# A change to a kernel

A Trainium2 kernel in raw Bass. Each change is traced through the code before it is run; then its result is given, and at the end why.

## The inputs

From the reference program:

~~~python
kernel_name = 'mk_recurrent_d1_jaxref_r4_6749d9'
~~~

The reference program's inputs, by name, type and shape:

~~~text
L0_attn_x: float32 [8, 512, 512]
L0_attn_Wq: float32 [512, 512]
L0_attn_bq: float32 [512]
L0_attn_Wk: float32 [512, 512]
L0_attn_bk: float32 [512]
L0_attn_Wv: float32 [512, 512]
L0_attn_bv: float32 [512]
L0_attn_Wo: float32 [512, 512]
L0_attn_bo: float32 [512]
L0_ffn_SU_ug: float32 [512]
L0_ffn_SU_dp: float32 [2048]
L0_ffn_Wscale_ug: float32 [4096]
L0_ffn_Wscale_dp: float32 [512]
L0_ffn_W_up: float32 [2048, 512]
L0_ffn_W_gate: float32 [2048, 512]
L0_ffn_W_down: float32 [512, 2048]
~~~

## The kernel

This version passes the check below. Parts that the changes do not touch are left out, as marked.

~~~python
from contextlib import ExitStack
import concourse.bass as bass
from concourse import mybir
F32 = mybir.dt.float32
F16 = mybir.dt.float16
BF16 = mybir.dt.bfloat16
I32 = mybir.dt.int32
ALU = mybir.AluOpType
ACT = mybir.ActivationFunctionType
AX_X = mybir.AxisListType.X
REDUCE_MAX = bass.bass_isa.ReduceOp.max
P = 128
CHUNKS, T, D = 8, 512, 512
F = 2048
HEAD_DIM = D // 16
KB = D // P
TB = T // P
NI = F // P
EPS = 1e-5
PAIRS = CHUNKS // 2
FP = NI // 2
QKV_GROUPS = 6
GROUPS = QKV_GROUPS + 2 * FP
LOADS = GROUPS + 2 * (KB + 1)
RING = (1, 2, 3, 4, 0)
X_SCALE = 256.0
TOP, TOP_SUM = 14, 12
# ... lines 28 to 33 stand in the diff
K, V, Q, O = range(4)
IS_GATE, IS_UP = 3, 4
GATE, UP = 0, 1
HI, LO = 0, 1
B11, B21, B22, T1, T2, T3, T4 = range(7)
B12 = T1
# ... lines 40 to 45 stand in the diff
PLAIN_BANKS = (0, 1, 2, 3, 4)
FOLD_BANK, DOWN_FOLD_BANK = (5, 6), 7
# ... lines 48 to 55 stand in the diff
ON_ACT = (K, Q, IS_GATE)
def tiles_before(p, g):
# ... lines 58 to 63 stand in the diff
    return (4 if slot_of(p, n) in (3, 4) else 0) + (LOADS * (p - 1) + n) // len(RING) + 1
def build(nc, x, wk_t, wv_t, wq_t, wo_t, ug_t, down_t, vecs, rows, su_in, ident_in, hada_in, out):
    scr_g = nc.dram_tensor("scr_g", (GROUPS, P, 4096), F16, kind="Internal").ap()
    scr_f = nc.dram_tensor("scr_f", (2 * FP, P, 1024), F32, kind="Internal").ap()
    scr_d = nc.dram_tensor("scr_d", (KB, P, 4096), F16, kind="Internal").ap()
    scr_o = nc.dram_tensor("scr_o", (P, 4096), F16, kind="Internal").ap()
    with ExitStack() as ctx_stack:
        def sb(name, shape, dt=F32):
            return ctx_stack.enter_context(nc.sbuf_tensor(name, shape, dt))
        def sem(name):
            return ctx_stack.enter_context(nc.semaphore(name))
# ... lines 75 to 78 left out
        xops = sb("xops", [P, 2, 2, 7, 512], F16)
        work = sb("work", [P, 14, 512])
        x_ln, t_sums, b12 = work[:, 0:8, :], work[:, 8:12, :], work[:, 12, :]
# ... lines 82 to 88 left out
        ident, hada = sb("ident", [P, P]), sb("hada", [P, P])
        vec = sb("vec", [P, VECS])
        raw_attn = [ctx[:, 0:4, :], ctx[:, 5:9, :], x_res[:, :, :]]
        raw_o = x_res[:, :, :]
        fly = x_res[:, :, :].rearrange("p a n -> p (a n)").rearrange("p (m k n) -> p m k n", m=2, k=KB)
        su_row = hsu[:, 1, :, :]
# ... lines 95 to 99 left out
            return (s_f if q % 4 < 2 else gate_g)[:, q % 2, :]
        amax = sb("amax", [P, 12])
# ... lines 102 to 108 stand in the diff
        s_attn, i_attn = sb("s_attn", [P, 4]), sb("i_attn", [P, 4])
        bv_in = sb("bv_in", [P, KB])
        s_ug, i_ug = sb("s_ug", [P, 2]), sb("i_ug", [P, 2])
        su2, bound = sb("su2", [P, 1]), sb("bound", [P, NI])
        s_h, i_h = sb("s_h", [P, NI]), sb("i_h", [P, NI])
# ... lines 114 to 123 left out
        bank = [ctx_stack.enter_context(nc.psum_tensor(f"bank{i}", [P, 512], F32)) for i in range(8)]
        ident_loaded, vec_loaded, hada_loaded = sem("ident_loaded"), sem("vec_loaded"), sem("hada_loaded")
        su_loaded, rows_loaded = sem("su_loaded"), sem("rows_loaded")
        x_first_loaded = [sem(f"x_first_loaded{t}") for t in range(2 * TB)]
        x_ln_loaded = [sem(f"x_ln_loaded{c}") for c in range(2)]
        attn_raw_loaded = [sem(f"attn_raw_loaded{m}") for m in range(4)]
        ug_loaded = [sem(f"ug_loaded{i}") for i in range(FP)]
# ... lines 131 to 135 left out
        s_loaded, s_stored = sem("s_loaded"), sem("s_stored")
        o_stored = sem("o_stored")
# ... lines 138 to 147 stand in the diff
        attn_hi, ug_hi, piece_made = sem("attn_hi"), sem("ug_hi"), sem("piece_made")
        s_summed, s_hi, s_made = sem("s_summed"), sem("s_hi"), sem("s_made")
        d_squared, d_bounded, d_flown = sem("d_squared"), sem("d_bounded"), sem("d_flown")
# ... lines 151 to 153 left out
        var_ready, rstd_ready, xn_ready, xp_done = sem("var_ready"), sem("rstd_ready"), sem("xn_ready"), sem("xp_done")
        b12_copied, x_hi, t_made = sem("b12_copied"), sem("x_hi"), sem("t_made")
        x_read, x_ready = sem("x_read"), sem("x_ready")
# ... lines 157 to 191 left out
        def attn_rows(w, fp):
            return w.rearrange("p k (r f n) -> p f k r n", r=2, f=2)[:, fp, :, :, :]
# ... lines 194 to 199 left out
        def wait_taken(eng, p, g, j):
            kind = kind_of(g)
            if kind in ON_ACT:
                eng.wait_ge(act_tiles, tiles_before(p, g) + j + 1)
            elif kind == V:
                eng.wait_ge(kv_made, 8 * p + 4 * (g // 3) + j + 1)
            else:
                eng.wait_ge(h_made, 32 * p + 4 * ((g - QKV_GROUPS) // 2) + j + 1)
# ... lines 208 to 228 left out
        def _(sp):
# ... lines 230 to 237 left out
            def load_down(e):
                if e == 0:
                    sp.wait_ge(attn_squared, 3)
                else:
                    sp.wait_ge(d_made, e)
                sp.dma_start(raw_down(e), down_t[e, :, :, :]).then_inc(d_loaded[e], 16)
            def store_down(e):
                sp.wait_ge(d_made, e + 1)
                for q in range(KB):
                    dst = scr_d[q, :, :].rearrange("p (a n) -> p a n", n=512)[:, :, e * P:(e + 1) * P]
                    src = made_down(e)[:, KB * q:KB * q + KB, :, :].rearrange("p k s n -> p (k s) n")
                    sp.dma_start(dst, src).then_inc(d_stored[e], 16)
# ... lines 250 to 295 left out
            for t in range(2 * TB):
                sp.dma_start(x_ln[:, t, :], x[t // TB, (t % TB) * P:(t % TB + 1) * P, :]) \
                    .then_inc(x_first_loaded[t], 16)
                if t == TB - 1:
                    sp.dma_start(ident[:, :], ident_in).then_inc(ident_loaded, 16)
            for m, w in ((K, wk_t), (V, wv_t), (Q, wq_t)):
                sp.dma_start(raw_attn[m], w).then_inc(attn_raw_loaded[m], 16)
                if m == K:
                    sp.dma_start(vec[:, :], vecs).then_inc(vec_loaded, 16)
            sp.dma_start(hada[:, :], hada_in).then_inc(hada_loaded, 16)
            sp.dma_start(su_row, su_in.partition_broadcast(P)).then_inc(su_loaded, 16)
            sp.dma_start(row[:, :, :], rows.partition_broadcast(P)).then_inc(rows_loaded, 16)
            for i in range(FP):
                sp.dma_start(raw_ug[:, i, :, :, :], ug_t[i, :, :, :, :]).then_inc(ug_loaded[i], 16)
            load_down(0)
            for n in range(GROUPS):
                if n >= QKV_GROUPS:
# ... lines 313 to 321 stand in the diff
            store_down(3)
# ... lines 323 to 344 left out
            for t in range(TB):
                sp.wait_ge(out_stored[t], 16 * CHUNKS)
# ... lines 347 to 380 stand in the diff
                if n < QKV_GROUPS:
                    m, fp = n % 3, n // 3
                    w = attn_rows((wk_t, wv_t, wq_t)[m], fp)
                    for k in range(KB):
                        pool.dma_start(s_raw[:, k, :, :], w[:, k, :, :]).then_inc(s_loaded, 16)
                else:
                    for q in (2 * (n - QKV_GROUPS), 2 * (n - QKV_GROUPS) + 1):
                        pool.wait_ge(stage_stored[q % 4], 16 * (q // 4 + 1))
                    pool.dma_start(s_raw.rearrange("p k r n -> p (k r n)"), scr_f[n - QKV_GROUPS, :, :]) \
# ... lines 390 to 392 left out
                pool.dma_start(scr_g[n, :, 2048:4096], half_slot(5)).then_inc(s_stored, 16)
# ... lines 394 to 416 stand in the diff
                    ctx_max_of(0)
                if n == S_EARLY:
                    rstd_of(1)
            for p in range(1, PAIRS):
                if p > 1:
                    rstd_of(p)
                ctx_max_of(p)
        @block.scalar
        def _(act):
            def square_attn(m):
                act.wait_ge(attn_raw_loaded[m], 16)
                if m:
# ... lines 429 to 439 stand in the diff
                if not kk:
# ... lines 441 to 447 left out
                act.activation(b12, bank[R_BANK[2]][:, :], ACT.Copy).then_inc(b12_copied, 1)
                for b, r in ((B11, 0), (B21, 1), (B22, 3)):
                    act.activation(xops[:, kk, HI, b, :], bank[R_BANK[r]][:, :], ACT.Copy).then_inc(x_hi, 1)
            def t_high(p, kk):
                n = 2 * p + kk
                act.wait_ge(t_made, 4 * (n - 2) + 4)
                act.activation(xops[:, kk, HI, T1:T4 + 1, :], t_sums, ACT.Copy).then_inc(x_hi, 1)
# ... lines 455 to 458 left out
            def attn_high(n):
                m = n % 3
                act.wait_ge(attn_scaled, m + 1)
                wait_half_slot(n)
                act.activation(first_piece(n)[:, HI, :, :, :], attn_rows(raw_attn[m], n // 3), ACT.Copy,
                               scale=s_attn[:, m:m + 1]).then_inc(attn_hi, 1)
            def square(i):
                act.wait_ge(ug_loaded[i], 16)
                if i >= 2:
                    act.wait_ge(normed, i - 1)
                act.activation(squares(i), raw_ug[:, i, :, :, :].rearrange("p m k n -> p (m k n)"), ACT.Square) \
                    .then_inc(squared, 1)
# ... lines 471 to 493 left out
            def square_down(e):
                act.wait_ge(d_loaded[e], 16)
                if e:
                    act.wait_ge(d_stored[e - 1], 64)
                act.activation(fly_down(e).rearrange("p k n -> p (k n)").bitcast(BF16)[:, 0:2048],
                               raw_down(e).rearrange("p k n -> p (k n)"), ACT.Square,
                               accum_out=amax[:, M_DOWN + e:M_DOWN + e + 1]).then_inc(d_squared, 1)
            def down_high(e):
                for a in range(2):
                    act.wait_ge(d_scaled, 4 * e + 2 * a + 2)
                    if not a:
                        act.wait_ge(d_folded, 4 * e + 4)
                    act.activation(made_down(e)[:, 8 * a:8 * a + 8, HI, :], fly_down(e)[:, 8 * a:8 * a + 8, :],
                                   ACT.Copy).then_inc(d_hi, 1)
# ... lines 508 to 538 left out
            def hidden_high(p, g, j):
# ... lines 540 to 543 left out
                act.activation(h[:, i, TILE_OF[j], HI, :], tile(g, j), ACT.Copy).then_inc(h_hi, 1)
            def take(p, g, j):
# ... lines 546 to 548 left out
                elif kind == IS_GATE:
                    take_gate(p, g, j)
                elif kind == IS_UP:
                    hidden_high(p, g, j)
            def late_high(n):
# ... lines 554 to 575 stand in the diff
                if g:
# ... lines 577 to 582 left out
            def silu_outs(c):
                for t in range(TB):
                    act.wait_ge(z_ready, 4 * c + t + 1)
# ... lines 586 to 596 stand in the diff
            late_high(4 * GROUPS - 2)
            late_high(4 * GROUPS - 1)
            s_high(S_EARLY)
# ... lines 600 to 614 stand in the diff
                    group(p, g)
                take(p, GROUPS - 1, 2)
                take(p, GROUPS - 1, 3)
                if p < PAIRS - 1:
# ... lines 619 to 626 left out
        def _(dve):
            class Chain:
                def __init__(self, counter):
                    self.counter, self.n = counter, 0
                def after(self, ins):
                    self.n += 1
                    ins.then_inc(self.counter, 1)
                    dve.wait_ge(self.counter, self.n)
            prep = Chain(prep_step)
            def pow2(src, factor, scale, inverse, top=TOP, least=TINY):
                t = pw[:, 0:src.free_size()]
                prep.after(dve.tensor_scalar(t, src, factor, None, ALU.mult))
                prep.after(dve.tensor_scalar(t.bitcast(I32), t.bitcast(I32), EXPONENT, None, ALU.bitwise_and))
                prep.after(dve.tensor_scalar(inverse.bitcast(I32), t.bitcast(I32), float(least << 23),
# ... lines 641 to 646 stand in the diff
                for t in range(2 * TB):
                    if p == 0:
                        dve.wait_ge(x_first_loaded[t], 16)
                    elif t % TB == 0:
                        dve.wait_ge(x_ln_loaded[t // TB], 16 * p)
                    last = dve.bn_stats(stats[:, t, :], x_ln[:, t, :])
                prep.after(last)
                for t in range(2 * TB):
                    last = dve.bn_aggr(mean_var[:, t, :], stats[:, t, :])
                prep.after(last)
                dve.tensor_scalar(var_eps[:, :], mean_var[:, :, 1], EPS, None, ALU.add).then_inc(var_ready, 1)
            def normalise(p):
                dve.wait_ge(rstd_ready, p + 1)
                prep.after(dve.tensor_scalar(rstd[:, :], rstd[:, :], X_SCALE, None, ALU.mult))
# ... lines 661 to 673 stand in the diff
                r = [bank[b][:, :] for b in R_BANK]
                dve.wait_ge(b12_copied, n - 1)
                dve.wait_ge(x_hi, 4 * n + 1)
                if kk:
                    dve.wait_ge(x_ready, n)
                dve.tensor_tensor(t_sums[:, 0, :], b12, r[0], ALU.subtract).then_inc(t_made, 1)
                dve.tensor_tensor(xops[:, kk, LO, B11, :], r[0], xops[:, kk, HI, B11, :], ALU.subtract)
                dve.wait_ge(x_hi, 4 * n + 3)
                dve.tensor_tensor(t_sums[:, 2, :], r[3], b12, ALU.subtract).then_inc(t_made, 1)
                dve.wait_ge(t_made, m + 1)
                dve.tensor_tensor(t_sums[:, 1, :], r[3], t_sums[:, 0, :], ALU.subtract).then_inc(t_made, 1)
                dve.tensor_tensor(xops[:, kk, LO, B21, :], r[1], xops[:, kk, HI, B21, :], ALU.subtract)
                dve.wait_ge(t_made, m + 3)
                dve.tensor_tensor(t_sums[:, 3, :], r[1], t_sums[:, 1, :], ALU.subtract).then_inc(t_made, 1)
# ... lines 688 to 775 left out
            def split_ctx(p, n):
                at = ctx_s(n)
                if n:
                    dve.wait_ge(ctx_split, 8 * p + n)
                prep.after(dve.tensor_scalar(at[:, HI, :], ctx_f(n), s_c[:, 0:1], None, ALU.mult))
                dve.scalar_tensor_tensor(at[:, LO, :], ctx_f(n), s_c[:, 0:1], at[:, HI, :],
# ... lines 782 to 788 stand in the diff
                    prep.after(dve.tensor_scalar(bv_in[:, :], vec[:, BV:BV + KB], s_attn[:, V:V + 1], X_SCALE,
                                                 ALU.mult, ALU.mult))
                dve.sem_inc(attn_scaled, 1)
            def attn_low(n):
# ... lines 793 to 802 stand in the diff
                dve.wait_ge(ug_hi, q + 1)
                last = dve.tensor_tensor(at[:, LO, :], stage(q), at[:, HI, :], ALU.subtract)
                if second:
                    last.then_inc(piece_made, 1)
            def s_sums(n):
                a11, a12, a21, a22 = (s_raw[:, k:k + 2, r, :] for r in range(2) for k in (0, 2))
                dve.wait_ge(s_loaded, 64 * (n + 1) if n < QKV_GROUPS else 64 * QKV_GROUPS + 16 * (n - QKV_GROUPS + 1))
                if n:
                    dve.wait_ge(s_made, n)
                prep.after(dve.tensor_tensor(s_sum[:, S1, :, :], a21, a22, ALU.add))
                dve.tensor_tensor(s_sum[:, S3, :, :], a11, a21, ALU.subtract)
                prep.after(dve.tensor_tensor(s_sum[:, S2, :, :], s_sum[:, S1, :, :], a11, ALU.subtract))
                dve.tensor_tensor(s_sum[:, S4, :, :], a12, s_sum[:, S2, :, :], ALU.subtract).then_inc(s_summed, 1)
            def s_low(n):
                src = s_sum.rearrange("p o k n -> p (o k n)")
                dve.wait_ge(s_hi, n + 1)
                if n < QKV_GROUPS:
                    m = n % 3
                    last = dve.scalar_tensor_tensor(s_out[:, LO, :], src, s_attn[:, m:m + 1], s_out[:, HI, :],
                                                    ALU.mult, ALU.subtract)
                else:
                    last = dve.tensor_tensor(s_out[:, LO, :], src, s_out[:, HI, :], ALU.subtract)
                last.then_inc(s_made, 1)
            def read_norms():
# ... lines 827 to 846 stand in the diff
                dve.scalar_tensor_tensor(hsu[:, UP, :, :], su_row, s_ug[:, UP:UP + 1], every,
                                         ALU.mult, ALU.mult).then_inc(hsu_ready, 1)
            def scale_hidden():
                prep.after(dve.tensor_tensor(su2[:, :], amax_all[:, M_SU:M_SU + 1], amax_all[:, M_SU:M_SU + 1],
# ... lines 851 to 869 left out
            def fly_rows(i, level):
# ... lines 871 to 886 left out
                else:
                    last.then_inc(flown, 1)
            def fly_down_level(e, level):
                raw, mid = raw_down(e), fly_down(e)
                if level == 0:
                    dve.wait_ge(d_squared, e + 1)
                last = butterfly(*((mid, raw) if level % 2 else (raw, mid)), 1 << level)
                if level < 3:
                    prep.after(last)
                else:
# ... lines 897 to 907 stand in the diff
                                             F ** -0.5, ALU.mult, ALU.mult))
            def take_down(e, j):
                dve.wait_ge(d_folded, 4 * e + j + 1)
                src = bank[DOWN_FOLD_BANK][:, :].rearrange("p (k n) -> p k n", k=KB)
                dve.tensor_tensor(fly_down(e)[:, KB * j:KB * j + KB, :], src,
                                  coef_e[:, KB * j:KB * j + KB].unsqueeze(2).to_broadcast([P, KB, P]),
                                  ALU.mult).then_inc(d_scaled, 1)
            def down_low(e):
                for a in range(2):
                    ks = slice(8 * a, 8 * a + 8)
                    dve.wait_ge(d_hi, 2 * e + a + 1)
                    dve.wait_ge(d_scaled, 4 * e + 2 * a + 2)
                    last = dve.tensor_tensor(made_down(e)[:, ks, LO, :], fly_down(e)[:, ks, :],
                                             made_down(e)[:, ks, HI, :], ALU.subtract)
                last.then_inc(d_made, 1)
# ... lines 923 to 939 left out
            def out_scale():
                prep.after(dve.tensor_scalar(o_out[:, :], i_c[:, :], o_in[:, 0:1], None, ALU.mult))
            def outputs(c):
                if c == 0:
                    for s in range(4):
                        dve.wait_ge(stage_stored[s], 16 * FP)
                gate_argument(c, 0)
                gate_argument(c, 1)
                for t in range(TB):
                    dve.wait_ge(o_done, 4 * c + t + 1)
                    dve.scalar_tensor_tensor(s_f[:, t % 2, :], bank[R_BANK[t]][:, :], o_out[:, 0:1], bo_row,
                                             ALU.mult, ALU.add).then_inc(o_read, 1)
# ... lines 952 to 954 left out
                    if t + 2 < TB:
                        gate_argument(c, t + 2)
                    dve.wait_ge(x_res_loaded[t], 16 * (c + 1))
                    dve.tensor_tensor(x_res[:, t, :], x_res[:, t, :], s_f[:, t % 2, :], ALU.add) \
# ... lines 959 to 999 stand in the diff
                    elif part == 3:
                        s_low(g - S_FROM)
# ... lines 1002 to 1031 left out
                hidden_low(p, GROUPS - 1, 2)
                hidden_low(p, GROUPS - 1, 3)
# ... lines 1034 to 1045 stand in the diff
            for j in range(4):
                hidden_low(0, GROUPS - 1, j)
            ctx_absmax(0)
            s_sums(S_EARLY)
            o_scale()
            ctx_scale(0)
            s_low(S_EARLY)
            for n in range(4):
# ... lines 1054 to 1079 stand in the diff
                    group(p, g)
                last_sums(p)
                ctx_absmax(p)
                if p < PAIRS - 1:
# ... lines 1084 to 1098 left out
        def _(pe):
            def plain_tile(g, j, kks):
                at, r, c = first_piece(g), ROW_OF[j], CHUNK_OF[j]
                terms = [(kk, dh, s, xs) for kk in kks for dh in range(2) for s, xs in ((HI, HI), (HI, LO), (LO, HI))]
                for n, (kk, dh, s, xs) in enumerate(terms):
                    mm = pe.matmul(plain_bank(g, j)[:, :], at[:, s, 2 * dh + kk, r, :],
                                   xops[:, kk, xs, PLAIN_B[dh][c], :],
                                   start=(n == 0 and kks[0] == 0), stop=(n == len(terms) - 1 and kks[-1] == 1))
                if kks[-1] == 1:
                    mm.then_inc(plain_done, 1)
# ... lines 1109 to 1112 left out
            def norm(i):
                pe.wait_ge(squared, i + 1)
# ... lines 1115 to 1121 stand in the diff
                        for k in range(KB):
                            mm = pe.matmul(bank[DOWN_FOLD_BANK][:, at:at + 1], at_squares[:, m, k, r, :], ones[:, :],
                                           start=(k == 0), stop=(k == KB - 1))
                mm.then_inc(normed, 1)
            def fold(n, second):
# ... lines 1127 to 1129 left out
                if q == 0:
                    pe.wait_ge(hsu_ready, 1)
                    pe.wait_ge(x_ready, 2)
                elif q >= 2:
                    pe.wait_ge(stage_made, q - 1)
# ... lines 1135 to 1137 left out
                mm.then_inc(fold_done, 1)
            def fold_down(e, j):
# ... lines 1140 to 1143 left out
                else:
                    pe.wait_ge(norms_read, 1)
                pe.matmul(bank[DOWN_FOLD_BANK][:, :], hada[:, :],
                          raw_down(e)[:, KB * j:KB * j + KB, :].rearrange("p k n -> p (k n)"),
# ... lines 1148 to 1173 stand in the diff
                        pe.wait_ge(z_ready, 8 * p - 4 + n + 2)
                    else:
                        pe.wait_ge(o_read, 8 * p - 4 + n - 2)
                elif n == 0:
# ... lines 1178 to 1180 left out
            def group(p, g):
                slot = slot_of(p, g)
                pe.wait_ge(slot_loaded[slot], 16 * loads_into(p, g))
                if g == 0:
                    pe.wait_ge(x_ready, 2 * p + 2)
                for n, (b, c) in enumerate(PRODUCTS):
                    wait_bank(p, g, n)
                    terms = [(kk, s, xs) for kk in range(2) for s, xs in ((HI, HI), (HI, LO), (LO, HI))]
                    for a, (kk, s, xs) in enumerate(terms):
# ... lines 1190 to 1209 stand in the diff
                p, cc = divmod(c, 2)
                if cc:
                    pe.wait_ge(z_ready, 4 * c - 4 + t + 1)
                elif p == 0:
# ... lines 1214 to 1221 left out
            def down_quad(c, a):
# ... lines 1223 to 1230 left out
                for b in range(KB):
# ... lines 1232 to 1236 left out
                    for t in range(TB):
# ... lines 1238 to 1240 left out
                        for n, (s, ws) in enumerate(((HI, HI), (HI, LO), (LO, HI))):
                            mm = pe.matmul(bank[D_BANK[t]][:, :], at[:, s, cols], w[:, ws, :],
                                           start=(a == 0 and b == 0 and n == 0),
                                           stop=(a == KB - 1 and b == KB - 1 and n == 2))
                mm.then_inc(quad_done, 1)
            def out_product(c, t):
                p, cc = divmod(c, 2)
                n = GROUPS + (KB + 1) * cc + KB
                slot = slot_of(p, n) if p else 0
                if t == 0:
                    pe.wait_ge(ctx_split, 8 * p + 8)
                    if p == 0:
# ... lines 1253 to 1259 stand in the diff
                if p == PAIRS - 1 and cc:
# ... lines 1261 to 1263 left out
                for f in range(KB):
                    at = ctx_s(4 * (f % 2) + 2 * (f // 2) + cc)
                    for s, ws in ((HI, HI), (HI, LO), (LO, HI)):
                        mm = pe.matmul(bank[R_BANK[t]][:, :], at[:, s, cols], quad(slot)[:, f, ws, :],
                                       start=(n == 0), stop=(n == 3 * KB - 1))
# ... lines 1269 to 1276 stand in the diff
                        first_group(g)
                    else:
# ... lines 1279 to 1292 stand in the diff
    import numpy as np
    import concourse.bacc as bacc
    from concourse.bass_utils import run_bass_kernel_spmd
    def part(name):
# ... lines 1297 to 1329 left out
~~~

## The check

Each version is built for the chip and then run in the instruction-level simulator with its race detector on. The run must end, and the outputs must be finite and agree with the reference within bounds. A version can fail by a data race, a semaphore race, a deadlock, NaN or inf, wrong values, a read of memory that it has not written, or a refusal by the build. The simulator fills memory that was never written with NaN and refuses most reads of bytes that still belong to an earlier tile.

## Change 1, to the kernel above

~~~diff
--- before.py
+++ after.py
@@ -28,6 +28,7 @@
 TINY, TINY_ROOT = 27, 77
 TINY_SQUARE = 2.0 ** -100
 EXPONENT = 0x7F800000
+ROOT_BITS = 127 << 22
 MARGIN = 1.02
 BK, BV, BQ, SU_UG, SU_DP, WS_GATE, WS_UP = 0, 4, 8, 12, 16, 32, 48
 VECS = 64
@@ -40,6 +41,8 @@
 PLAIN_B = ((B11, B12), (B21, B22))
 S1, S2, S3, S4, A11, A12, A22 = range(7)
 PRODUCTS = ((A11, B11), (S2, T2), (S3, T3), (S1, T1), (A12, B21), (S4, B22), (A22, T4))
+FIRST_BLOCKS = ((0, B11), (0, B21), (1, B11), (1, B21), (0, B12), (0, B22), (1, B12), (1, B22))
+FIRST_TOKENS = {B11: 0, B21: 1, B12: 2, B22: 3}
 ROW_OF, CHUNK_OF = (1, 0, 0, 1), (1, 0, 1, 0)
 TILE_OF = tuple(2 * r + c for r, c in zip(ROW_OF, CHUNK_OF))
 SEED_TILE, W_TILE, U_TILE, FIRST_TILE = 1, 2, 3, 0
@@ -48,8 +51,9 @@
 D_BANK = (7, 0, 1, 2)
 R_BANK = (3, 4, 5, 6)
 QUADS = (0, 2, 1, 3)
-FOLD_DOWN_AT = ((1, 3), (2, 1), (2, 3), (3, 1))
-S_FROM = 8
+DOWN_FROM, DOWN_EVERY = 14, 17
+SCALE_DOWN_AT, FOLD_DOWN_AT, DOWN_HIGH_AT, DOWN_LOW_AT = 4, (5, 7, 9, 11), 13, 14
+S_FROM = 4
 S_EARLY = GROUPS - S_FROM
 def kind_of(g):
     return g % 3 if g < QKV_GROUPS else IS_GATE + (g - QKV_GROUPS) % 2
@@ -58,6 +62,9 @@
     return 4 * (p * sum(kind_of(j) in ON_ACT for j in range(GROUPS)) + sum(kind_of(j) in ON_ACT for j in range(g)))
 def nth(p, g):
     return GROUPS * (p - 1) + g
+def down_of(n):
+    e, at = divmod(n - DOWN_FROM, DOWN_EVERY)
+    return (e, at) if 0 <= e < KB else (None, None)
 def slot_of(p, n):
     return RING[(LOADS * (p - 1) + n) % len(RING)]
 def loads_into(p, n):
@@ -102,7 +109,6 @@
         amax_all = sb("amax_all", [P, 12])
         M_SU, M_GATE, M_UP, M_COEF, M_DOWN = 4, 5, 6, 7, 8
         norms = sb("norms", [P, 2 * NI])
-        half = sb("half", [P, 2 * NI])
         minus_half = sb("minus_half", [P, 2 * TB])
         ones = sb("ones", [P, 1], BF16)
         pw = sb("pw", [P, NI])
@@ -138,10 +144,10 @@
         x_res_loaded = [sem(f"x_res_loaded{t}") for t in range(TB)]
         out_stored = [sem(f"out_stored{t}") for t in range(TB)]
         prep_step = sem("prep_step")
-        halves_set, ones_set, pool_step = sem("halves_set"), sem("ones_set"), sem("pool_step")
+        halves_set, ones_set = sem("halves_set"), sem("ones_set")
         attn_squared, attn_bounded, attn_scaled = sem("attn_squared"), sem("attn_bounded"), sem("attn_scaled")
         squared, normed = sem("squared"), sem("normed")
-        norms_read, norms_ready = sem("norms_read"), sem("norms_ready")
+        norms_read = sem("norms_read")
         max_ready, max_all_ready = sem("max_ready"), sem("max_all_ready")
         coef_ready, hsu_ready, flown = sem("coef_ready"), sem("hsu_ready"), sem("flown")
         fold_done, stage_made = sem("fold_done"), sem("stage_made")
@@ -313,9 +319,9 @@
                     store_stage(2 * (n - QKV_GROUPS))
                     store_stage(2 * (n - QKV_GROUPS) + 1)
                 store_piece(n)
-                if n % 4 == 2 and n >= 10:
-                    load_down((n - 10) // 4 + 1)
-                    store_down((n - 10) // 4)
+                if n in (8, 12, 16):
+                    load_down(n // 4 - 1)
+                    store_down(n // 4 - 2)
                 if n == GROUPS - 3:
                     sp.wait_ge(flown, FP)
                     sp.dma_start(raw_o, wo_t).then_inc(attn_raw_loaded[O], 16)
@@ -347,34 +353,19 @@
         @block.gpsimd
         def _(pool):
             pool.memset(minus_half[:, :], -0.5).then_inc(halves_set, 1)
-            pool.memset(half[:, :], 0.5).then_inc(halves_set, 1)
-            pool.wait_ge(halves_set, 2)
-            class Chain:
-                def __init__(self):
-                    self.n = 0
-                def after(self, ins):
-                    self.n += 1
-                    ins.then_inc(pool_step, 1)
-                    pool.wait_ge(pool_step, self.n)
-            chain = Chain()
+            pool.wait_ge(halves_set, 1)
             def rstd_of(p):
                 pool.wait_ge(var_ready, p + 1)
                 pool.tensor_tensor(rstd[:, :], var_eps[:, :], minus_half[:, :], ALU.pow).then_inc(rstd_ready, 1)
             def all_max(a, b):
                 return pool.partition_all_reduce(amax_all[:, a:b], amax[:, a:b], P, REDUCE_MAX)
-            def root_max(a):
-                chain.after(all_max(a, a + 1))
-                return pool.tensor_tensor(amax_all[:, a:a + 1], amax_all[:, a:a + 1], half[:, 0:1], ALU.pow)
             def ctx_max_of(p):
                 pool.wait_ge(ctx_max_ready, p + 1)
                 pool.partition_all_reduce(ctx_max_all[:, :], ctx_max[:, 8:9], P, REDUCE_MAX) \
                     .then_inc(ctx_max_all_ready, 1)
             def down_bound(e):
                 pool.wait_ge(d_squared, e + 1)
-                chain.after(all_max(M_DOWN + e, M_DOWN + e + 1))
-                at = amax_all[:, M_DOWN + e:M_DOWN + e + 1]
-                chain.after(pool.tensor_scalar(at, at, MARGIN, TINY_SQUARE, ALU.mult, ALU.max))
-                pool.tensor_tensor(at, at, half[:, 0:1], ALU.pow).then_inc(d_bounded, 1)
+                all_max(M_DOWN + e, M_DOWN + e + 1).then_inc(d_bounded, 1)
             def load_blocks(n):
                 if n:
                     pool.wait_ge(s_summed, n)
@@ -394,23 +385,21 @@
             rstd_of(0)
             for m in (K, V, Q):
                 pool.wait_ge(attn_squared, m + 1)
-                root_max(m).then_inc(attn_bounded, 1)
+                all_max(m, m + 1).then_inc(attn_bounded, 1)
             pool.wait_ge(max_ready, 1)
-            all_max(M_SU, M_SU + 1).then_inc(max_all_ready, 1)
-            pool.wait_ge(norms_read, 1)
-            pool.tensor_tensor(norms[:, :], norms[:, :], half[:, :], ALU.pow).then_inc(norms_ready, 1)
+            all_max(M_GATE, M_UP + 1).then_inc(max_all_ready, 1)
+            down_bound(0)
             pool.wait_ge(max_ready, 2)
-            all_max(M_GATE, M_UP + 1).then_inc(max_all_ready, 1)
-            pool.wait_ge(max_ready, 3)
             all_max(M_COEF, M_COEF + 1).then_inc(max_all_ready, 1)
-            down_bound(0)
             load_blocks(0)
             for n in range(GROUPS):
                 if n + 1 < GROUPS:
                     load_blocks(n + 1)
-                if n in (1, 5, 9):
-                    down_bound(1 + n // 4)
+                if n == 12:
+                    down_bound(3)
                 store_sums(n)
+                if n in (3, 7):
+                    down_bound(n // 4 + 1)
                 if n == S_EARLY - 1:
                     pool.wait_ge(o_max_ready, 1)
                     all_max(O, O + 1).then_inc(o_bounded, 1)
@@ -429,11 +418,11 @@
                     act.wait_ge(attn_squared, m)
                 act.activation(attn_unkept(), raw_attn[m].rearrange("p a n -> p (a n)"), ACT.Square,
                                accum_out=amax[:, m:m + 1]).then_inc(attn_squared, 1)
-            def first_x_high(kk):
-                act.wait_ge(xp_done, 4 * kk + 4)
-                banks = R_BANK if kk else D_BANK
-                for r, b in enumerate((B11, B21, B12, B22)):
-                    act.activation(xops[:, kk, HI, b, :], bank[banks[r]][:, :], ACT.Copy).then_inc(x_hi, 1)
+            def first_x_high(a):
+                kk, b = FIRST_BLOCKS[a]
+                act.wait_ge(xp_done, 4 if a < 4 else 8)
+                src = bank[(R_BANK if kk else D_BANK)[FIRST_TOKENS[b]]]
+                act.activation(xops[:, kk, HI, b, :], src[:, :], ACT.Copy).then_inc(x_hi, 1)
             def x_high(p, kk):
                 n = 2 * p + kk
                 act.wait_ge(xp_done, 4 * n + 4)
@@ -554,22 +543,24 @@
                 if n >= 0 and kind_of(n // 4) == IS_UP:
                     hidden_high(0, n // 4, n % 4)
             def first_group(g):
-                e, step = divmod(g - 5, 4)
                 for j in range(4):
+                    e, at = down_of(4 * g + j)
+                    before = down_of(4 * g + j + 1)
                     if kind_of(g) != IS_UP:
                         take(0, g, j)
                     late_high(4 * g + j - 2)
-                    if g < 3 and 3 * g + j < FP and j < 3:
-                        square(3 * g + j)
+                    if g == 0 and j == 2:
+                        square(2)
+                    elif g == 1 or (g == 2 and j == 0):
+                        square(3 + 4 * (g - 1) + j)
                     if j == 0 and g < 4:
                         attn_high(g + 2)
-                    if j in (0, 2) and QKV_GROUPS <= g + 2 < GROUPS:
+                    if j in (1, 3) and QKV_GROUPS <= g + 2 < GROUPS:
                         ug_high(g + 2, j // 2)
-                    if 0 <= e < KB:
-                        if step == 0 and j == 1:
-                            square_down(e)
-                        elif step == 3 and j == 3:
-                            down_high(e)
+                    if before[1] == 0:
+                        square_down(before[0])
+                    if at == DOWN_HIGH_AT:
+                        down_high(e)
                     if j == 2 and g >= S_FROM:
                         s_high(g - S_FROM)
             def group(p, g):
@@ -586,11 +577,15 @@
                     act.activation(gate_g[:, t % 2, :], gate_g[:, t % 2, :], ACT.Silu).then_inc(gate_ready, 1)
             square_attn(K)
             square_attn(V)
+            for a in range(6):
+                first_x_high(a)
+            attn_high(0)
+            first_x_high(6)
+            first_x_high(7)
             square_attn(Q)
-            first_x_high(0)
-            attn_high(0)
-            first_x_high(1)
             attn_high(1)
+            square(0)
+            square(1)
             act.wait_ge(vec_loaded, 16)
             for g in range(GROUPS):
                 first_group(g)
@@ -600,15 +595,12 @@
             o_high()
             s_high(S_EARLY + 1)
             s_high(S_EARLY + 2)
+            silu_outs(0)
             x_high(1, 0)
             t_high(1, 0)
             s_high(S_EARLY + 3)
-            silu_outs(0)
-            s_high(S_EARLY + 4)
             x_high(1, 1)
             t_high(1, 1)
-            for n in range(S_EARLY + 5, GROUPS):
-                s_high(n)
             silu_outs(1)
             for p in range(1, PAIRS):
                 for g in range(GROUPS):
@@ -641,6 +633,18 @@
                                              -float(top << 23), ALU.max, ALU.add))
                 prep.after(dve.tensor_scalar(scale.bitcast(I32), inverse.bitcast(I32), -1.0,
                                              float(254 << 23), ALU.mult, ALU.add))
+            def root_scale(src, scale, inverse, top, least):
+                t = pw[:, 0:src.free_size()]
+                prep.after(dve.tensor_scalar(t, src, MARGIN * MARGIN, None, ALU.mult))
+                prep.after(dve.tensor_scalar(t.bitcast(I32), t.bitcast(I32), 1, EXPONENT,
+                                             ALU.logical_shift_right, ALU.bitwise_and))
+                prep.after(dve.tensor_scalar(inverse.bitcast(I32), t.bitcast(I32), float((least - 64) << 23),
+                                             float((64 - top) << 23), ALU.max, ALU.add))
+                prep.after(dve.tensor_scalar(scale.bitcast(I32), inverse.bitcast(I32), -1.0,
+                                             float(254 << 23), ALU.mult, ALU.add))
+            def root(t):
+                prep.after(dve.tensor_scalar(t.bitcast(I32), t.bitcast(I32), 1, None, ALU.logical_shift_right))
+                prep.after(dve.tensor_scalar(t.bitcast(I32), t.bitcast(I32), float(ROOT_BITS), None, ALU.add))
             def absmax(dst, src):
                 return dve.tensor_reduce(dst, src, AX_X, ALU.max, apply_absolute_value=True)
             def ln_stats(p):
@@ -661,13 +665,13 @@
                 for t in range(2 * TB):
                     dve.tensor_scalar(x_ln[:, t, :], x_ln[:, t, :], mean_var[:, t, 0:1], rstd[:, t:t + 1],
                                       ALU.subtract, ALU.mult).then_inc(xn_ready, 1)
-            def first_x_low(kk):
-                banks = R_BANK if kk else D_BANK
-                for r, b in enumerate((B11, B21, B12, B22)):
-                    dve.wait_ge(x_hi, 4 * kk + r + 1)
-                    last = dve.tensor_tensor(xops[:, kk, LO, b, :], bank[banks[r]][:, :], xops[:, kk, HI, b, :],
-                                             ALU.subtract)
-                last.then_inc(x_ready, 1)
+            def first_x_low(a):
+                kk, b = FIRST_BLOCKS[a]
+                src = bank[(R_BANK if kk else D_BANK)[FIRST_TOKENS[b]]]
+                dve.wait_ge(x_hi, a + 1)
+                last = dve.tensor_tensor(xops[:, kk, LO, b, :], src[:, :], xops[:, kk, HI, b, :], ALU.subtract)
+                if b == B22:
+                    last.then_inc(x_ready, 1)
             def x_sums(p, kk):
                 n = 2 * p + kk
                 m = 4 * (n - 2)
@@ -782,7 +786,7 @@
                                          ALU.mult, ALU.subtract).then_inc(ctx_split, 1)
             def weight_scale(m):
                 dve.wait_ge(attn_bounded, m + 1)
-                pow2(amax_all[:, m:m + 1], MARGIN, s_attn[:, m:m + 1], i_attn[:, m:m + 1], TOP_SUM, TINY_ROOT)
+                root_scale(amax_all[:, m:m + 1], s_attn[:, m:m + 1], i_attn[:, m:m + 1], TOP_SUM, TINY_ROOT)
                 prep.after(dve.tensor_scalar(i_attn[:, m:m + 1], i_attn[:, m:m + 1], 1.0 / X_SCALE, None, ALU.mult))
                 if m == V:
                     dve.wait_ge(vec_loaded, 16)
@@ -793,10 +797,8 @@
                 m = n % 3
                 at = first_piece(n)
                 dve.wait_ge(attn_hi, n + 1)
-                for k in range(KB):
-                    last = dve.scalar_tensor_tensor(at[:, LO, k, :, :], attn_rows(raw_attn[m], n // 3)[:, k, :, :],
-                                                    s_attn[:, m:m + 1], at[:, HI, k, :, :], ALU.mult, ALU.subtract)
-                last.then_inc(piece_made, 1)
+                dve.scalar_tensor_tensor(at[:, LO, :, :, :], attn_rows(raw_attn[m], n // 3), s_attn[:, m:m + 1],
+                                         at[:, HI, :, :, :], ALU.mult, ALU.subtract).then_inc(piece_made, 1)
             def ug_low(n, second):
                 q, k0 = 2 * (n - QKV_GROUPS) + second, 0 if second else 2
                 at = first_piece(n)[:, :, k0:k0 + 2, :, :].rearrange("p s k r n -> p s (k r n)")
@@ -827,20 +829,18 @@
                 dve.wait_ge(normed, FP)
                 dve.tensor_scalar(norms[:, :], bank[DOWN_FOLD_BANK][:, 0:2 * NI], MARGIN, TINY_SQUARE,
                                   ALU.mult, ALU.max).then_inc(norms_read, 1)
-            def su_max():
-                dve.wait_ge(vec_loaded, 16)
-                absmax(amax[:, M_SU:M_SU + 1], vec[:, SU_UG:SU_UG + KB]).then_inc(max_ready, 1)
-            def norms_max():
-                dve.wait_ge(norms_ready, 1)
+                dve.wait_ge(norms_read, 1)
+                root(norms[:, :])
                 dve.tensor_reduce(amax[:, M_GATE:M_UP + 1], norms[:, :].rearrange("p (m i) -> p m i", m=2),
                                   AX_X, ALU.max).then_inc(max_ready, 1)
             def scale_gate_up():
-                dve.wait_ge(max_all_ready, 2)
+                dve.wait_ge(max_all_ready, 1)
+                dve.wait_ge(su_loaded, 16)
+                prep.after(absmax(amax_all[:, M_SU:M_SU + 1], su_row.rearrange("p k n -> p (k n)")))
                 prep.after(dve.tensor_scalar(pw[:, 2:4], amax_all[:, M_GATE:M_UP + 1], amax_all[:, M_SU:M_SU + 1],
                                              None, ALU.mult))
                 pow2(pw[:, 2:4], D ** 0.5, s_ug[:, :], i_ug[:, :], TOP_SUM)
                 dve.wait_ge(hada_loaded, 16)
-                dve.wait_ge(su_loaded, 16)
                 every = hada[:, :].unsqueeze(1).to_broadcast([P, KB, P])
                 prep.after(dve.scalar_tensor_tensor(hsu[:, GATE, :, :], su_row, s_ug[:, GATE:GATE + 1], every,
                                                     ALU.mult, ALU.mult))
@@ -897,11 +897,14 @@
                     last.then_inc(d_flown, 1)
             def scale_down(e):
                 at = slice(e, e + 1)
-                dve.wait_ge(max_all_ready, 3)
+                dve.wait_ge(max_all_ready, 2)
                 dve.wait_ge(d_bounded, e + 1)
                 dve.wait_ge(rows_loaded, 16)
+                d_norm = amax_all[:, M_DOWN + e:M_DOWN + e + 1]
+                prep.after(dve.tensor_scalar(d_norm, d_norm, MARGIN, TINY_SQUARE, ALU.mult, ALU.max))
+                root(d_norm)
                 prep.after(dve.tensor_tensor(pw[:, 4:5], amax_all[:, M_COEF:M_COEF + 1],
-                                             amax_all[:, M_DOWN + e:M_DOWN + e + 1], ALU.mult))
+                                             d_norm, ALU.mult))
                 pow2(pw[:, 4:5], (F * P) ** 0.5, s_d[:, at], i_d[:, at])
                 prep.after(dve.tensor_scalar(coef_e[:, :], coef_down[:, :], s_d[:, at], None, ALU.mult))
                 prep.after(dve.tensor_scalar(ws_row[:, e * P:(e + 1) * P], ws_row[:, e * P:(e + 1) * P], i_d[:, at],
@@ -959,41 +962,36 @@
                         .then_inc(out_ready, 1)
             def first_weights(g, part):
                 if part == 0 and g < 4:
-                    if g == 0:
-                        weight_scale(Q)
                     attn_low(g + 2)
-                if g == 0 and part == 1:
-                    su_max()
+                if g == 2 and part == 2:
+                    read_norms()
                 if g == 3:
                     if part == 0:
-                        read_norms()
+                        scale_gate_up()
+                    elif part == 1:
                         fly_rows(0, 0)
-                    elif part == 1:
+                    elif part == 2:
                         fly_rows(0, 1)
-                        norms_max()
-                        scale_gate_up()
-                    elif part == 2:
                         scale_hidden()
-                    return
-                e, step = divmod(g - 5, 4)
-                if 0 <= e < KB:
-                    if step == 0 and part >= 2:
-                        fly_down_level(e, part - 2)
-                    elif step == 1 and part < 2:
-                        fly_down_level(e, part + 2)
-                    elif step == 1 and part == 2:
-                        scale_down(e)
-                    elif step >= 2 and part in (0, 2):
-                        take_down(e, 2 * (step - 2) + part // 2)
-                    elif step == 3 and part == 3:
-                        down_low(e)
-                if part in (1, 3) and QKV_GROUPS <= g + 2 < GROUPS:
-                    ug_low(g + 2, part // 2)
+                if part == 0 and QKV_GROUPS <= g + 1 < GROUPS:
+                    ug_low(g + 1, True)
+                if part == 2 and QKV_GROUPS <= g + 2 < GROUPS:
+                    ug_low(g + 2, False)
                 if 4 <= g < 2 * FP + 2:
                     if g % 2 == 0 and part == 3:
                         fly_rows(g // 2 - 1, 0)
                     elif g % 2 and part == 0:
                         fly_rows(g // 2 - 1, 1)
+                e, at = down_of(4 * g + part)
+                if e is not None:
+                    if at < 4:
+                        fly_down_level(e, at)
+                    elif at == SCALE_DOWN_AT:
+                        scale_down(e)
+                    elif at - 1 in FOLD_DOWN_AT:
+                        take_down(e, FOLD_DOWN_AT.index(at - 1))
+                    elif at == DOWN_LOW_AT:
+                        down_low(e)
                 if g >= S_FROM:
                     if part == 1:
                         s_sums(g - S_FROM)
@@ -1034,12 +1032,17 @@
             dve.memset(ones[:, :], 1.0).then_inc(ones_set, 1)
             ln_stats(0)
             normalise(0)
+            for a in range(4):
+                first_x_low(a)
             weight_scale(K)
+            first_x_low(4)
+            first_x_low(5)
             attn_low(0)
-            first_x_low(0)
+            first_x_low(6)
+            first_x_low(7)
             weight_scale(V)
-            first_x_low(1)
             attn_low(1)
+            weight_scale(Q)
             for g in range(GROUPS):
                 first_group(g)
             o_absmax()
@@ -1054,26 +1057,21 @@
                 split_ctx(0, n)
             o_low()
             s_sums(S_EARLY + 1)
-            ln_stats(1)
-            s_low(S_EARLY + 1)
-            normalise(1)
-            s_sums(S_EARLY + 2)
             for n in range(4, 8):
                 split_ctx(0, n)
+            s_low(S_EARLY + 1)
+            s_sums(S_EARLY + 2)
+            out_scale()
+            ln_stats(1)
             s_low(S_EARLY + 2)
+            normalise(1)
+            outputs(0)
+            s_sums(S_EARLY + 3)
             x_sums(1, 0)
             t_low(1, 0)
-            s_sums(S_EARLY + 3)
-            out_scale()
             s_low(S_EARLY + 3)
-            outputs(0)
-            s_sums(S_EARLY + 4)
-            s_low(S_EARLY + 4)
             x_sums(1, 1)
             t_low(1, 1)
-            for n in range(S_EARLY + 5, GROUPS):
-                s_sums(n)
-                s_low(n)
             outputs(1)
             for p in range(1, PAIRS):
                 for g in range(GROUPS):
@@ -1115,7 +1113,6 @@
                 at_squares = squares(i).rearrange("p (m k r n) -> p m k r n", m=2, k=KB, r=2)
                 if i == 0:
                     pe.wait_ge(ones_set, 1)
-                    pe.wait_ge(x_ready, 2)
                 for m in range(2):
                     for r in range(2):
                         at = m * NI + 8 * r + i
@@ -1148,26 +1145,26 @@
                           start=True, stop=True).then_inc(d_folded, 1)
             def first_group(g):
                 pe.wait_ge(piece_made, g + 1)
-                e, step = divmod(g - 5, 4)
                 if g == 0:
                     for kk in range(2):
                         pe.wait_ge(x_ready, kk + 1)
-                        for j in range(3):
+                        for j in range(4):
                             plain_tile(g, j, (kk,))
-                    plain_tile(g, 3, (0, 1))
-                    norm(0)
-                    norm(1)
-                    norm(2)
+                        if kk == 0:
+                            norm(0)
+                            norm(1)
                     return
                 for j in range(4):
-                    if j in (0, 2) and QKV_GROUPS <= g + 2 < GROUPS:
-                        fold(g + 2, j // 2)
                     wait_plain_bank(g, j)
                     plain_tile(g, j, (0, 1))
-                    if g < 3 and 3 * g + j < FP and j < 3:
-                        norm(3 * g + j)
-                    if 0 <= e < KB and (step, j) in FOLD_DOWN_AT:
-                        fold_down(e, FOLD_DOWN_AT.index((step, j)))
+                    n = 2 + 4 * (g - 1) + j
+                    if n < FP:
+                        norm(n)
+                    if QKV_GROUPS <= g + 2 < GROUPS and j in (0, 2):
+                        fold(g + 2, j // 2)
+                    e, at = down_of(4 * g + j)
+                    if at in FOLD_DOWN_AT:
+                        fold_down(e, FOLD_DOWN_AT.index(at))
             def wait_bank(p, g, n):
                 if g == 0:
                     if n < 3:
@@ -1190,20 +1187,29 @@
                         mm = pe.matmul(bank[n][:, :], weight_of(slot, s, b, kk), xops[:, kk, xs, c, :],
                                        start=(a == 0), stop=(a == 5))
                     mm.then_inc(product_done, 1)
+            def first_transposes():
+                for c in range(2):
+                    for t in range(TB):
+                        pe.wait_ge(xn_ready, TB * c + t + 1)
+                        for k in range(KB):
+                            dh, kk = divmod(k, 2)
+                            to = bank[(R_BANK if kk else D_BANK)[2 * c + dh]]
+                            mm = pe.transpose(to[:, t * P:(t + 1) * P], x_ln[:, TB * c + t, k * P:(k + 1) * P],
+                                              ident[:, :])
+                            if t == TB - 1:
+                                mm.then_inc(xp_done, 1)
             def transposes(p, kk):
+                if p == 1 and kk:
+                    pe.wait_ge(x_read, 1)
                 if kk == 0:
                     pe.wait_ge(xn_ready, 8 * p + 8)
-                    if p == 1:
-                        wait_taken(pe, 0, GROUPS - 1, 3)
-                        pe.wait_ge(stage_made, 4 * FP)
-                    elif p:
+                    if p > 1:
                         pe.wait_ge(summed, 7 * nth(p, 0))
-                banks = D_BANK if p == 0 and not kk else R_BANK
                 for r, (c, k) in enumerate(((0, kk), (0, kk + 2), (1, kk), (1, kk + 2))):
-                    if p and kk:
+                    if kk == (p > 1):
                         pe.wait_ge(o_read, 8 * p - 8 + r + 1)
                     for t in range(TB):
-                        mm = pe.transpose(bank[banks[r]][:, t * P:(t + 1) * P],
+                        mm = pe.transpose(bank[R_BANK[r]][:, t * P:(t + 1) * P],
                                           x_ln[:, TB * c + t, k * P:(k + 1) * P], ident[:, :])
                     mm.then_inc(xp_done, 1)
             def wait_down_bank(c, t):
@@ -1253,7 +1259,12 @@
                         pe.wait_ge(o_made, 1)
                     else:
                         pe.wait_ge(slot_loaded[slot], 16 * loads_into(p, n))
-                    if p < PAIRS - 1:
+                    if p == 0 and cc == 0:
+                        wait_taken(pe, 0, GROUPS - 1, 3)
+                        pe.wait_ge(stage_made, 4 * FP)
+                    elif p == 0:
+                        pe.wait_ge(x_ready, 4)
+                    elif p < PAIRS - 1:
                         pe.wait_ge(x_ready, 2 * p + 3 + cc)
                     elif cc == 0:
                         pe.wait_ge(summed, 7 * nth(PAIRS, 0))
@@ -1269,8 +1280,7 @@
                         n += 1
                 mm.then_inc(o_done, 1)
             pe.wait_ge(ident_loaded, 16)
-            transposes(0, 0)
-            transposes(0, 1)
+            first_transposes()
             for p in range(PAIRS):
                 for g in range(GROUPS):
                     if p == 0:
@@ -1279,14 +1289,16 @@
                         group(p, g)
                 for a in range(KB):
                     down_quad(2 * p, a)
-                    if a == 2 and p < PAIRS - 1:
+                    if a == 2 and 0 < p < PAIRS - 1:
                         transposes(p + 1, 0)
                 for t in range(TB):
                     out_product(2 * p, t)
                 for a in range(KB):
                     down_quad(2 * p + 1, a)
                     if a == 0 and p < PAIRS - 1:
-                        transposes(p + 1, 1)
+                        transposes(p + 1, 1 if p else 0)
+                    if a == 2 and p == 0:
+                        transposes(1, 1)
                 for t in range(TB):
                     out_product(2 * p + 1, t)
 def kernel(**inputs):
~~~

### Trace

1. Hunks in order.
- Constants: ROOT_BITS, FIRST_BLOCKS, FIRST_TOKENS, down_of. DOWN_FROM=14, DOWN_EVERY=17, and S_FROM goes 8→4, so S_EARLY = 22-4 = 18.
- half, pool_step and norms_ready are removed.
- SP: load_down/store_down move to n = 8, 12, 16.
- Pool: the pow steps go; down_bound and all_max are reordered.
- ACT: first_x_high per block, squares earlier, ug_high at j = 1, 3, silu_outs(0) before x_high(1,0).
- DVE: root_scale and root, first_x_low per block, attn_low merged, first_weights rescheduled, and a new order of the tail around ln_stats(1).
- PE: first_transposes, norm and fold places, transposes(1, ·) moved, out_product waits.

2. First transposes. Does each x block land in the bank that is read? `dh, kk = divmod(k, 2)` writes bank 2*c+dh of D_BANK or R_BANK. For k=3, c=1: dh=1, kk=1, R_BANK[3]=6, and FIRST_TOKENS[B22]=3 reads bank 6. xp_done reaches 4 after c=0 and 8 after c=1. Blocks a<4 are B11 and B21 only, all c=0, so `4 if a < 4 else 8` matches. TensorE matmuls complete in program order, as the Trainium skill's TensorE page states.

3. Tile 3 of group 0 now starts at kk=0. Taking plain banks 0 to 3 for the four tiles, bank 3 is R_BANK[0], the kk=1 B11 block. x_ready 1 fires at a=5, (0,B22). The (1,B11) block is a=2 and was split before that on the same queue. Bank 7, used by norm(0), held a=0. Both are free, and `pe.wait_ge(x_ready, kk + 1)` closes it.

4. root_scale arithmetic. For a square with biased exponent 127+x, the shift and mask leave floor((127+x)/2). For x=4 that is 65, and +64 gives 129, the root's exponent. For x=5 it gives 130, one high, so the scale is half as large and cannot overflow. The least term is 77-64=13, positive, and all values are multiples of 2^23, exact in fp32. root() gives an estimate never below the root apart from fp32 rounding, which MARGIN covers.

5. max_ready now has read_norms as 1 and the coefficient maximum as 2, provided that the hidden scale_hidden makes it. Pool waits 1, raises max_all_ready, then runs down_bound(0). scale_gate_up waits 1 and scale_down waits 2. The su maximum is written by DVE itself under prep.after before its use. No count disagrees.

6. Merged attn_low. The source is k step 512, r step 256, n step 1: three free dimensions (k and r even fold into one). With k and r folded two remain, and nothing printed forbids that.

7. Down pipeline, e=0: square at 13, levels 14-17, scale 18, folds 19, 21, 23, 25, takes one later, high at 27, low at 28. SP at n=8 waits d_made 1 from slot 28, and square_down(1) at slot 30 needs that load and store. For e=3: start 65, square at 64 needs d_made 3 from slot 62, scale_down(3) at slot 69. Pool at n=12 passes load_blocks(13), whose s_summed 13 comes from s_sums(12) at g=16, part 1, slot 65. It progresses. What fly_down(0) and s_raw alias is left out, so their earlier first writes cannot be judged here.

8. Sum blocks in the first pass. s_sums(g-4) for g=4..21 covers blocks 0..17, and the tail covers 18, 19, 20, 21, so the total of 22 is right. The question is whether Pool's loop can keep up with the new DVE tail.

Pool near the end:
- n=17: load_blocks(18), store_sums(17), o_max_ready, all_max(O), ctx_max_of(0).
- n=18: load_blocks(19), store_sums(18), then `if n == S_EARLY: rstd_of(1)`.
- n=19: load_blocks(20), store_sums(19).

`rstd_of(1)` begins with `pool.wait_ge(var_ready, p + 1)`, that is var_ready ≥ 2. Its only second increment is the last line of ln_stats(1) on DVE.

9. DVE tail: s_sums(18), o_scale, ctx_scale, s_low(18), four split_ctx, o_low, s_sums(19), four split_ctx, s_low(19), **s_sums(20)**, out_scale, ln_stats(1), s_low(20), normalise(1).

s_sums(20) waits `64 * QKV_GROUPS + 16 * (n - QKV_GROUPS + 1)` = 384 + 16*15 = 624. Blocks 0..19 supply 6*64 + 14*16 = 608. The missing 16 comes from load_blocks(20) alone, issued in Pool's iteration n=19.

10. Follow it. Pool stands in n=18 at var_ready ≥ 2. DVE stands at s_loaded ≥ 624 with ln_stats(1) behind it. Pool cannot reach n=19 until DVE runs ln_stats(1), and DVE cannot reach that until Pool issues load_blocks(20). Each stream runs its own instructions in order, and both waits are unconditional. Could another engine help? var_ready is raised only in ln_stats. Blocks are loaded only by `load_blocks(n + 1)` and the first load_blocks(0). No escape appears.

Checked against the earlier order: S_EARLY was 14, with s_sums(15), ln_stats(1), s_low(15), normalise(1), s_sums(16). Pool at n=14 had already issued load_blocks(15), and DVE asked for block 16 only after ln_stats(1). The order was consistent there. The change put S_EARLY+2 in front of ln_stats(1) while rstd_of(1) stayed at n == S_EARLY.

11. Rest of the tail, briefly. silu_outs(0) before x_high(1,0) on ACT agrees with outputs(0) before x_sums(1,0) on DVE. transposes(1,0) waits o_read 1..4, which outputs(0) makes. transposes(1,1) waits x_read 1. These agree, but they lie behind the blocked point.

12. Weighing. The Pool/DVE cycle at var_ready and s_loaded holds on every schedule. A race from an unseen alias is possible but not shown. The forecast is that the run stops near the end of pair 0's first pass, Pool waiting in rstd_of(1) and DVE in s_sums(20), with the other engines piling up behind them.

Verdict before the run: it deadlocks (chance of passing: 3 in 100).

### Result

The version deadlocked.

~~~text
DeadlockException: Deadlock detected!
simulate(): machine quiescent with 41 timeline(s) still parked — deadlock:
  core 0 I-1408: parked on SemWait { wait: SyncWait { sync_type: semaphore, id: 177, ant_name: Some("s_summed"), wait_mode: sem_ge_imm, wait_value: Some(21), wait_reg: None }, receive_overhead_ns: 4 }
  core 0 I-242: parked on SemWait { wait: SyncWait { sync_type: semaphore, id: 216, ant_name: Some("quad_done"), wait_mode: sem_ge_imm, wait_value: Some(5), wait_reg: None }, receive_overhead_ns: 0 }
  core 0 I-3433: parked on SemWait { wait: SyncWait { sync_type: semaphore, id: 147, ant_name: Some("s_loaded"), wait_mode: sem_ge_imm, wait_value: Some(624), wait_reg: None }, receive_overhead_ns: 11 }
  core 0 I-726: parked on SemWait { wait: SyncWait { sync_type: semaphore, id: 192, ant_name: Some("var_ready"), wait_mode: sem_ge_imm, wait_value: Some(2), wait_reg: None }, receive_overhead_ns: 35 }
  core 0 I-8153: parked on SemWait { wait: SyncWait { sync_type: semaphore, id: 218, ant_name: Some("z_ready"), wait_mode: sem_ge_imm, wait_value: Some(1), wait_reg: None }, receive_overhead_ns: 29 }
[cut]
~~~

## Trying a fix

Step 10 found this fault: Pool is parked on var_ready 2 in rstd_of(1), DVE on s_loaded 624 in s_sums(20). The repair must issue load_blocks(20) before rstd_of(1). Moving the call to n == S_EARLY + 1 does so and keeps the new DVE order.

~~~diff
--- before.py
+++ after.py
@@ -405,5 +405,5 @@
                     all_max(O, O + 1).then_inc(o_bounded, 1)
                     ctx_max_of(0)
-                if n == S_EARLY:
+                if n == S_EARLY + 1:
                     rstd_of(1)
             for p in range(1, PAIRS):
~~~

Pool now issues load_blocks(20) after s_sums(19), then serves rstd_of(1). DVE can pass 624, run ln_stats(1) and reach normalise(1); block 21 is loaded one iteration later, after s_sums(20), and needed only after outputs(0). No count changes. The z_ready and s_summed waits should clear as consequences. The risk is a race or alias in left-out lines, such as work, s_raw or the banks, that the stop hid. Chance of passing: 70 in 100.

The patched version passed the check.

The pass confirms the forecast: Pool and DVE get past the cycle, and no hidden race or alias shows in the simulator; the patched version was not run on a chip. The patch cures the fault. "must issue load_blocks(20) before rstd_of(1)" is too strong: `s_sums(S_EARLY + 2)` could go behind `ln_stats(1)`, at the cost of part of the new DVE order. Given up is `rstd_of(1)` ahead of `store_sums(19)`.

## Why change 1 failed

The rule comes from the code: two in-order streams deadlock when each waits for an increment queued behind the other's wait. Before the change `s_sums(S_EARLY + 1)` preceded `ln_stats(1)` and `s_sums(S_EARLY + 2)` followed it, so Pool's wait in `rstd_of(1)` at `n == S_EARLY` could be met; the change put both in front of `ln_stats(1)`. The Trainium skill's page on debugging hangs lists unsatisfiable semaphore waits as a cause, so a chip would hang too (not run).

The trace in hindsight. The forecast before the run was right, by the real cause, and steps 8 to 10 decided it. Recounting also confirms the down slots in step 7 (13, 14, 18, 28, 62, 65, 69), the exponents in step 4 and the `o_read` waits 1 to 4 in step 11. Step 5 leaned on the left-out part of `scale_hidden`, and step 7 left open the unseen aliases of `fly_down` and `s_raw`. The pass of the patched version, which differs only in the line before `rstd_of(1)`, settles those doubts for the simulator.

To carry over. When a change moves a consumer such as `s_sums(S_EARLY + 2)` ahead of the producer of another engine's wait, compute the count it needs and check that the other engine issues that increment before its own wait on that producer.
